# A change to a kernel

A Trainium2 kernel in raw Bass. Each change is traced through the code before it is run; then its result is given, and at the end why.

## The inputs

From the reference program:

~~~python
kernel_name = 'mk_prb_d2_jaxref_r8_4517a7'
~~~

The reference program's inputs, by name, type and shape:

~~~text
L0_attn_h: float32 [16, 256, 128]
L0_attn_Wqvk: float32 [128, 384]
L0_attn_Wo: float32 [128, 128]
L0_ffn_router_w: float32 [8, 128]
L0_ffn_router_b: float32 [8]
L0_ffn_W: float32 [8, 128, 256]
L0_ffn_V: float32 [8, 128, 256]
L0_ffn_W_out: float32 [8, 256, 128]
L1_attn_Wq: float32 [8, 16, 16]
L1_attn_Wk: float32 [8, 16, 16]
L1_attn_Wv: float32 [8, 16, 16]
L1_attn_W1: float32 [128, 128]
L1_attn_W2: float32 [128, 128]
L1_attn_gn_w: float32 [128]
L1_attn_gn_b: float32 [128]
L1_ffn_Wr: float32 [128, 8]
L1_ffn_br: float32 [8]
L1_ffn_W1: float32 [8, 128, 512]
L1_ffn_b1: float32 [8, 512]
L1_ffn_W2: float32 [8, 512, 128]
L1_ffn_b2: float32 [8, 128]
~~~

## The kernel

This version passes the check below. Parts that the changes do not touch are left out, as marked.

~~~python
from contextlib import ExitStack
import concourse.bass as bass
from concourse import mybir
F32 = mybir.dt.float32
F32R = mybir.dt.float32r
BF16 = mybir.dt.bfloat16
U32 = mybir.dt.uint32
ALU = mybir.AluOpType
ACT = mybir.ActivationFunctionType
AX = mybir.AxisListType
ds = bass.ds
P = 128
B, S, D = 16, 256, 128
N = B * S
NT = N // P
TB = S // P
EPS = 1e-5
H0, HD0 = 16, 8
# ... lines 19 to 31 left out
GH = 4
G0 = B * H0 // GH
G1 = B * H1 // GH
MIDDLE = 39
GPB0 = H0 // GH
RING = 8
# ... lines 38 to 41 left out
FIND = 21
COLLECTS = FIND + 2
# ... lines 44 to 46 left out
PAIRS = RING // 2
R0 = 6 * HD0
# ... lines 49 to 61 left out
def build(nc, a, out):
    ctx = ExitStack()
    with ctx:
        def sb(name, shape, dt=F32, where=ctx):
            return where.enter_context(nc.sbuf_tensor(name, shape, dt))
# ... lines 67 to 72 left out
        ident = sb("ident", [P, P])
# ... lines 74 to 79 left out
        before = sb("before", [P, P], BF16)
# ... lines 81 to 83 left out
        std = sb("std", [P, NT])
        rstd = sb("rstd", [P, NT])
        shift = sb("shift", [P, NT])
        w1_qk = [sb(f"w1_qk_{i}", [P, 2 * P]) for i in ("hi", "lo")]
        w1_p = [sb(f"w1_p_{i}", [P, PROJ1]) for i in ("hi", "lo")]
        w2_a = sb("w2_a", [P, D])
        gn_w = sb("gn_w", [P, D])
        gn_b = sb("gn_b", [P, 1])
        rb1 = sb("rb1", [P, E])
        b2 = sb("b2", [P, E])
        rank_e = sb("rank_e", [P, E])
        eps = sb("eps", [P, 1])
        warm = sb("warm", [P, 1])
        rb1_s = sb("rb1_s", [P, H1])
        gates = sb("gates", [P, NT, E])
        era = ExitStack()
        w1_raw = sb("w1_raw", [P, 2 * P + PROJ1], where=era)
        y_top = sb("y_top", [P, NT, D], where=era)
        v_all = sb("v_all", [P, NT, H0 + 1, HD0], where=era)
        logits0 = sb("logits0", [P, NT, E], where=era)
        w_q = sb("w_q", [P, P], where=era)
        w_k = sb("w_k", [P, P], where=era)
        w_vr = sb("w_vr", [P, D + E], where=era)
        rb0 = sb("rb0", [P, E], where=era)
        w_o = sb("w_o", [P, D], where=era)
        zero = sb("zero", [P, 512], where=era)
        places = sb("places", [P, P + 2 * NT + 1], where=era)
        w_up = sb("w_up", [P, E, 2, FH0], where=era)
        w_dn = sb("w_dn", [P, E, 2, D], where=era)
        picked = sb("picked", [P, 2, NT, E], where=era)
        r_a = sb("r_a", [P, 2, NT, E], where=era)
        r_b = sb("r_b", [P, 2, NT, E], where=era)
        r_s = sb("r_s", [P, 8, 2, NT], where=era)
        rank = sb("rank", [P, NT, E], where=era)
        chosen = sb("chosen", [P, NT, E], BF16, where=era)
        carry = sb("carry", [P, E, NT], where=era)
        tok_in = sb("tok_in", [P, ST], U32, where=era)
        tok_out = sb("tok_out", [P, ST], U32, where=era)
        tok = sb("tok", [P, 4, ST], where=era)
        found = sb("found", [P, 2, ST], where=era)
        which = sb("which", [P, 2, ST], where=era)
        p_both = sb("p_both", [P, 2, ST], where=era)
        p_slot = sb("p_slot", [P, ST], where=era)
        xn_rows = sb("xn_rows", [P, NT, XW], where=era)
        xn_flat = xn_rows.rearrange("p t c -> p (t c)")
        pick_p = xn_rows[:, :, D:XW].rearrange("p t c -> p c t")
        y_more = xn_flat[:, 0:NT * D].rearrange("p (t c) -> p t c", c=D)
        xg = xn_rows[:, 0:ST, :]
        xgT = xn_flat[:, ST * XW:ST * XW + SLOTS]
        y_sb = y_more[:, 0:ST, :]
        act_s = sb("act_s", [P, 2, FH0], where=era)
        act_t = sb("act_t", [P, 2, FH0], where=era)
# ... lines 136 to 142 stand in the diff
        q_st = sb("q_st", [P, PAIRS, GH, S], BF16, where=era)
        k_st = sb("k_st", [P, PAIRS, GH, S], BF16, where=era)
        qk_p = sb("qk_p", [P, 4, PARTS0, S], BF16, where=era)
        qk_rest = sb("qk_rest", [P, 2, 2, S], where=era)
        with ExitStack() as part:
            tables = sb("tables", [P, 2, P], where=part)
            stats = sb("stats", [P, 4, TB, 6], where=part)
            xT = sb("xT", [P, 2, S], where=part)
        with ExitStack() as part:
            stats1 = sb("stats1", [P, NT, 6], where=part)
            o_ring = sb("o_ring", [P, 2, S], where=part)
            probs = sb("probs", [P, HELD, 3, 512], where=part)
            in_tile = sb("in_tile", [P, 2 * NT, SLOT_TILES], BF16, where=part)
            of_tile = sb("of_tile", [P, 2 * NT, 2, SLOT_TILES], BF16, where=part)
            of_row = y_top.rearrange("p t d -> p (t d)").bitcast(BF16).rearrange("p (n r) -> p n r", r=SLOT_ROWS)
        era.close()
        era = ExitStack()
        x_hl = sb("x_hl", [P, 2, N], where=era)
        gT = sb("gT", [P, 2 * P], where=era)
        w1_h = sb("w1_h", [P, E, FH1], where=era)
        w1_l = sb("w1_l", [P, E, FH1], where=era)
        w_raw = sb("w_raw", [P, 2, FH1], where=era)
        w1_first = sb("w1_first", [P, FH1], where=era)
        with ExitStack() as part:
            gam = sb("gam", [P, 2, S], where=part)
            odd_rows = sb("odd_rows", [P, 1], where=part)
            v1 = sb("v1", [P, NT, D + E], where=part)
            sg = sb("sg", [P, NT, D], where=part)
            qk1 = sb("qk1", [P, B, 2, S], where=part)
            p1 = sb("p1", [P, NT, E], where=part)
            p1_s = sb("p1_s", [P, 3, NT], where=part)
            p1_x = sb("p1_x", [P, 2, NT, E], where=part)
            logits1 = p1_x[:, 1, :, :]
            order = sb("order", [P, NT, E, E], where=part)
            sc = sb("sc", [P, 3, GH, 3 * P], where=part)
            with ExitStack() as sub:
                xn1_ring = sb("xn1_ring", [P, 2, TB, D], where=sub)
            with ExitStack() as sub:
                v1_ring = sb("v1_ring", [P, 2, TB, H1, 2 * HD1], where=sub)
                q_odd = sb("q_odd", [P, 2, S], where=sub)
                o1 = sb("o1", [P, S], where=sub)
                ret = sb("ret", [P, 2, TB, D], where=sub)
                sq = sb("sq", [P, TB, D], where=sub)
                ss1, sd1, rs1 = (sb(n, [P, 2, TB, H1], where=sub) for n in ("ss1", "sd1", "rs1"))
                z = sb("z", [P, 2, TB, D], where=sub)
                zT = sb("zT", [P, 2, S], where=sub)
        with ExitStack() as part:
            acc = sb("acc", [P, BLK], where=part)
            w2_h = sb("w2_h", [P, E, FH1], where=part)
            gate_b = sb("gate_b", [P, E, BLK], where=part)
            yt = sb("yt", [P, 2, BLK], where=part)
            f_h = sb("f_h", [P, 4, BLK], where=part)
# ... lines 195 to 197 left out
        ps = ctx.enter_context(nc.psum_tensor("ps", [P, 8, 512], F32))
# ... lines 199 to 224 left out
        o_turned, wv_put, wv_mm = sem("o_turned"), sem("wv_put"), sem("wv_mm")
        inverted = sem("inverted")
        v_here = sem("v_here")
        rden_done = sem("rden_done")
        wvn_done, wo_mm, at_put, x_attn, x1_done = (sem(n) for n in ("wvn_done", "wo_mm", "at_put", "x_attn", "x1_done"))
# ... lines 230 to 257 left out
        def num(g): return g[0] * RING + g[1]
        def div(g, by): return g[0] * (RING // by) + g[1] // by
        def plus(g, k): return g[0], g[1] + k
        def at(g, size): return g[1] % size
        def known(g): return isinstance(g[0], int)
        def run_groups(slot, middle=None, tail=0):
            for n in range(G0 + tail):
# ... lines 265 to 280 left out
        def past(g, n):
            return not known(g) or num(g) >= n
        def due(g, after):
            if (g[1] - after) % 2 or not past(g, after) or known(g) and num(g) - after >= 2 * B:
                return None
            return div(plus(g, -after), 2)
        def within(g, total):
            return not known(g) or num(g) < total
# ... lines 289 to 321 left out
        LAST = G0 + TAIL0 - 1
# ... lines 323 to 333 left out
        ps_m = ps[0:2 * GH, 6, S:S + P]
        def ps_heads(t): return ps[:, 6, 2 * S - (t + 1) * P:2 * S - t * P]
        ps_tok = ps[:, 7, 0:S]
# ... lines 337 to 344 left out
        def _(sp):
# ... lines 346 to 363 left out
            def load_half(b, half, r, n):
                u = n // 2
                st, slot, step = ((k_st, 1, -1), (q_st, 4, 1))[n % 2]
                src = bass.AP(qk_parts.tensor, ((b * PARTS0 + slot) * P + (half * 2 + u) * GH) * S,
                              [[H0 * S, 3 * HD0], [step * P * S, 2], [1, GH * S]])
# ... lines 369 to 374 left out
            for u in range(2):
                sp.dma_start(k_st[u * HALF + R0:u * HALF + R0 + 1, :, :, :].rearrange("o r n t -> o (r n t)").rearrange("o (n t) -> o n t", t=P),
                             ones_h[0:PAIRS * GH * S // P, :]).then_inc(ones_row, 16)
# ... lines 378 to 389 left out
            def move_max(g):
                r = at(g, RING)
# ... lines 392 to 398 left out
            def clear(c):
                rows = y_tok.rearrange("(p r) d -> p (r d)", p=P).rearrange("p (c n k) -> p c n k", c=CLEARS, k=512)
                sp.dma_start(rows[:, c], zero[:, :].unsqueeze(1).broadcast_to([P, 2 * N * D // P // CLEARS // 512, 512])).then_inc(cleared, 16)
# ... lines 402 to 406 left out
            def slot(g):
                if within(plus(g, 2), G0):
                    move_max(plus(g, 2))
# ... lines 410 to 426 left out
                if g[1] % 2 == 1 and within(plus(g, 7), G0):
                    far = plus(g, 7)
                    sp.wait_ge(st_done, num(g) + 1)
                    if at(far, GPB0) == 0:
                        wait_stored(div(far, GPB0))
                    load_pair(div(far, GPB0), at(far, GPB0) // 2, at(far, RING) // 2)
# ... lines 433 to 458 left out
            def load_gate(j, e):
                sp.dma_start(gate_b[:, e, :], gate_rows[e:e + 1, ds(j * BLK, BLK)].broadcast_to([P, BLK])).then_inc(gate_in[e], 16)
# ... lines 461 to 483 left out
        def _(pool):
# ... lines 485 to 504 left out
            def add_router_bias():
                pool.wait_ge(late_in, LATE_IN * 16)
                pool.wait_ge(v_put, B + CREDIT)
                nc.gpsimd.tensor_tensor(logits0[:, :, :], v_all[:, :, H0, :], rb0[:, :].unsqueeze(1).broadcast_to(by_expert), ALU.add).then_inc(route_p, 1)
            add_router_bias()
            low0(B - 1, 3)
            def put_values(b, u):
                for t in range(TB):
                    last = nc.gpsimd.tensor_copy(v_ring[:, u, t, :, 0:HD0],
# ... lines 514 to 517 left out
            def weigh_best(c):
                pool.wait_ge(route_d, c + 1)
                nc.gpsimd.tensor_tensor(r_a[:, 1, :, :], r_a[:, 0, :, :], rank_e[:, :].unsqueeze(1).broadcast_to(by_expert), ALU.mult)\
# ... lines 521 to 529 left out
            def place_choices():
                pool.wait_ge(route_p, 5)
                both = [P, 2, NT, E]
                nc.gpsimd.tensor_tensor(r_a[:, :, :, :], picked[:, :, :, :], rank[:, :, :].unsqueeze(1).broadcast_to(both), ALU.mult).then_inc(route_p, 1)
            def mark_tiles(n):
                pool.wait_ge(tiles_marked, n + 1)
                some = slice(n * NT // 2, (n + 1) * NT // 2)
                nc.gpsimd.tensor_tensor(of_tile[:, some, 1, :], in_tile[:, some, :],
                                        places[:, P + some.start:P + some.stop].unsqueeze(2).broadcast_to([P, NT // 2, SLOT_TILES]), ALU.mult)\
# ... lines 539 to 556 left out
            def cut_off(tiles, done):
                nc.gpsimd.affine_select(tiles, tiles, pattern=[[0, GH], [1, P]], compare_op=ALU.is_ge, fill=0.0, base=0, channel_multiplier=-1)\
                  .then_inc(done, 1)
            def slot(g):
# ... lines 561 to 570 left out
                if within(g, G0):
                    pool.wait_ge(exp_done, num(g) + 1)
                    cut_off(probs[:, at(g, HELD), 1:3, :].rearrange("p c (h k) -> p (c h) k", h=2)[:, :, 0:P], early_cut)
                    cut_off(probs[:, at(g, HELD), 0, :].rearrange("p (h k) -> p h k", h=GH), late_cut)
                if g[1] % GPB0 == 2 and past(g, GPB0 + 2) and within(plus(g, GPB0 - 2), G0):
                    pool.wait_ge(pv_done, num(g) - 2)
                    put_values(div(plus(g, GPB0 - 2), GPB0), (g[1] // GPB0 + 1) % 2)
# ... lines 578 to 607 left out
            def step(b):
# ... lines 609 to 612 left out
                if b >= 1:
                    pool.wait_ge(z_a, b)
                    tiles = z[:, (b - 1) % 2, :, :]
                    nc.gpsimd.tensor_tensor(tiles, tiles, gn_w[:, :].unsqueeze(1).broadcast_to([P, TB, D]), ALU.mult).then_inc(z_b, 1)
# ... lines 617 to 629 left out
            for b in range(B + 1):
# ... lines 631 to 633 left out
                for k in ((0,), (1,), (2, 3), (4,), (5, 6), (7,))[b - 8] if 8 <= b < 14 else ():
                    pool.wait_ge(gates_done, k + 1)
                    tiles = slice(k * (NT // PARTS), (k + 1) * (NT // PARTS))
                    nc.gpsimd.tensor_tensor(order[:, tiles, :, :], order[:, tiles, :, :],
                                            p1[:, tiles, :].unsqueeze(2).broadcast_to([P, NT // PARTS, E, E]), ALU.mult).then_inc(gates_done, 1)
# ... lines 639 to 658 left out
        def _(act):
            for dst, name in ((ident[:, :], "ident"), (w_k[:, :], "w_k"), (w_q[:, :], "w_q"), (w_vr[:, :], "w_vr")):
# ... lines 661 to 693 left out
            def negate_max(g):
                act.wait_ge(mtr_done, num(g) + 1)
                if past(g, 4):
                    act.wait_ge(mrow_in[at(g, 4)], div(g, 4) * 16)
                nc.scalar.activation(m_neg[:, at(g, 4), :], ps_m, ACT.Copy, scale=-1.0).then_inc(mneg_done, 1)
            def evacuate(g):
                act.wait_ge(pv_done, num(g) + 1)
                if past(g, 2):
                    act.wait_ge(o_turned, num(g) - 1)
                nc.scalar.activation(o_ring[:, at(g, 2), :], ps_o, ACT.Copy).then_inc(o_evac, 1)
# ... lines 704 to 714 left out
            def slot(g):
                if within(plus(g, 2), G0):
                    negate_max(plus(g, 2))
                if past(g, 3) and within(plus(g, -3), G0):
                    evacuate(plus(g, -3))
# ... lines 720 to 723 left out
                if within(g, G0):
                    act.wait_ge(st_done, num(g) + 1)
                    if past(g, 3):
                        act.wait_ge(pv_done, num(g) - 2)
                    nc.scalar.activation(probs[:, at(g, HELD), :, :], ps[:, 3:6, :], ACT.Exp, scale=float(D) ** -0.5)\
# ... lines 729 to 731 left out
                if num(g) == G0:
                    deviation1(1, EARLY)
                if num(g) == G0 + 1:
                    act.wait_ge(rstd_ready, B + 2)
                    normalise(0, 0)
                if num(g) == G0 + 2:
                    normalise(1, 1)
                if num(g) == G0 + 3:
# ... lines 740 to 873 left out
        def _(dve):
# ... lines 875 to 884 left out
            def scale_of(b, v):
# ... lines 886 to 889 left out
                nc.vector.reciprocal(rstd[:, some], std[:, some]).then_inc(rstd_ready, 1)
                dve.wait_ge(rstd_ready, b + 1)
                nc.vector.scalar_tensor_tensor(out=shift[:, some].rearrange("p (v t) -> p v t", v=2), in0=ps_moments(v // 2)[:, :, :, 0], scalar=-1.0,
                                               in1=rstd[:, some].rearrange("p (v t) -> p v t", v=2), op0=ALU.mult, op1=ALU.mult).then_inc(rstd_ready, 1)
# ... lines 894 to 903 left out
            def parts0(b, v):
# ... lines 905 to 917 left out
                if isinstance(b, int) and b == B - 4:
                    dve.wait_ge(late_in, LATE_IN * 16)
                    for dst, src in ((ident_h, ident[:, :]), (mask_qk, tables[:, 0, :]), (before, tables[:, 1, :])):
# ... lines 921 to 937 left out
            def mark_best(c):
# ... lines 939 to 942 left out
                nc.vector.tensor_tensor(r_a[:, 0, :, :], here, best[c].unsqueeze(2).broadcast_to(by_expert), ALU.is_equal).then_inc(route_d, 1)
            def pick_first(c):
                dve.wait_ge(route_p, c + 2)
                then(nc.vector.tensor_reduce(lead[:, c, :], r_a[:, 1, :, :], AX.X, ALU.max))
                last = nc.vector.tensor_tensor(picked[:, c, :, :], r_a[:, 1, :, :], lead[:, c, :].unsqueeze(2).broadcast_to(by_expert), ALU.is_equal)
# ... lines 948 to 950 left out
                else:
                    then(last)
                    then(nc.vector.scalar_tensor_tensor(out=left, in0=picked[:, 0, :, :], scalar=-3e38, in1=logits0[:, :, :], op0=ALU.mult, op1=ALU.add))
# ... lines 954 to 958 left out
            def count_ahead():
# ... lines 960 to 962 left out
                nc.vector.tensor_tensor_scan(flat[1], carry[:, :, :].rearrange("p e t -> p (e t)"), flat[0], 0.0, ALU.mult, ALU.add).then_inc(route_d, 1)
# ... lines 964 to 970 left out
            def index_rows():
                then(nc.vector.scalar_tensor_tensor(out=row, in0=quarter, scalar=float(-SLOT_ROWS), in1=place, op0=ALU.mult, op1=ALU.add))
                then(nc.vector.scalar_tensor_tensor(out=tile_of, in0=lead, scalar=float(CAP // SLOT_ROWS), in1=quarter, op0=ALU.mult, op1=ALU.add))
            def mark_tiles(n):
                some = slice(n * NT // 2, (n + 1) * NT // 2)
                shape = [P, NT // 2, SLOT_TILES]
                nc.vector.tensor_tensor(in_tile[:, some, :], tile_of.rearrange("p c t -> p (c t)")[:, some].unsqueeze(2).broadcast_to(shape),
                                        places[:, CAP // SLOT_ROWS:CAP // SLOT_ROWS + SLOT_TILES].unsqueeze(1).broadcast_to(shape), ALU.is_equal).then_inc(tiles_marked, 1)
            def mark_rows(n):
                some = slice(n * 2 * NT // MARKS, (n + 1) * 2 * NT // MARKS)
                shape = [P, 2 * NT // MARKS, SLOT_ROWS]
                nc.vector.tensor_tensor(of_row[:, some, :], row.rearrange("p c t -> p (c t)")[:, some].unsqueeze(2).broadcast_to(shape),
                                        places[:, 0:SLOT_ROWS].unsqueeze(1).broadcast_to(shape), ALU.is_equal).then_inc(rows_marked, 1)
# ... lines 984 to 988 left out
            def index_out():
                dve.wait_ge(slots_put, 2)
                whole, empty, beyond, less = (tok[:, k, :] for k in range(4))
                then(nc.vector.scalar_tensor_tensor(out=whole, in0=found[:, 1, :], scalar=float(P), in1=found[:, 0, :], op0=ALU.mult, op1=ALU.add))
                nc.vector.tensor_scalar(empty, whole, 0.5, NOWHERE, ALU.is_lt, ALU.mult)
                then(nc.vector.tensor_scalar(beyond, whole, N + 0.5, float(N), ALU.is_gt, ALU.mult))
# ... lines 995 to 999 left out
            def take_weights():
                dve.wait_ge(expert_rows, ST * 16)
                nc.vector.tensor_tensor(p_both[:, 0, :], xg[:, :, D], which[:, 0, :], ALU.mult).then_inc(weighted, 1)
                nc.vector.tensor_tensor(p_both[:, 1, :], xg[:, :, D + 1], which[:, 1, :], ALU.mult).then_inc(weighted, 1)
                dve.wait_ge(weighted, 2)
                nc.vector.tensor_tensor(p_slot[:, :], p_both[:, 0, :], p_both[:, 1, :], ALU.add).then_inc(weighted, 1)
            def weigh_experts():
                dve.wait_ge(pick_e, 1)
                then(nc.vector.tensor_scalar(r_s[:, 2, 0, :], r_s[:, 1, 0, :], 1.0, None, ALU.add))
                then(nc.vector.reciprocal(pick_p[:, 0, :], r_s[:, 2, 0, :]))
                nc.vector.tensor_tensor(pick_p[:, 1, :], r_s[:, 1, 0, :], pick_p[:, 0, :], ALU.mult).then_inc(weights_here, 1)
            def centre_values():
                w_v = w1_raw[:, 2 * P:3 * P].rearrange("p (h d) -> p h d", h=H1)
                then(nc.vector.tensor_reduce(rb1_s[:, 0:H1], w_v, AX.X, ALU.add))
                then(nc.vector.scalar_tensor_tensor(out=w_v, in0=rb1_s[:, 0:H1].unsqueeze(2).broadcast_to([P, H1, HD1]), scalar=-1.0 / HD1,
                                                    in1=w_v, op0=ALU.mult, op1=ALU.add))
            def split_layer1(parts, src):
                hi, lo = parts
                then(nc.vector.tensor_copy(r32(hi[:, :]), src))
                nc.vector.tensor_tensor(r32(lo[:, :]), src, hi[:, :], ALU.subtract).then_inc(consts_ready, 1)
            def row_max(g):
                row_max_late(g)
                row_max_early(g)
            def row_max_early(g):
                dve.wait_ge(early_done, num(g) + 1)
                first = 3 if ahead_of_all(g) else 0
                nc.vector.tensor_reduce(m8[:, at(g, 2), :, 0], ps[:, first, :].rearrange("p (h k) -> p h k", h=GH), AX.X, ALU.max).then_inc(early_max, 1)
            def row_max_late(g):
                dve.wait_ge(late_done, num(g) + 1)
                if past(g, 2):
                    dve.wait_ge(mtr_done, num(g) - 1)
                first = 3 if ahead_of_all(g) else 0
                nc.vector.tensor_reduce(m8[:, at(g, 2), :, 1], ps[:, first + 1:first + 3, :].rearrange("p c (h k) -> p (c h) k", h=2),
                                        AX.X, ALU.max).then_inc(late_max, 1)
            row_max((0, 0))
            row_max((0, 1))
            def variance_of(tiles):
                dve.wait_ge(x1_done, tiles.stop)
                for t in range(tiles.start, tiles.stop):
                    nc.vector.bn_aggr(moments[:, t, :], stats1[:, t, :]).then_inc(moments_done, 1)
                dve.wait_ge(moments_done, NT + tiles.stop)
                nc.vector.tensor_scalar(var[:, tiles], moments[:, tiles, 1], EPS, None, ALU.add).then_inc(var_ready, 1)
            def stats_of(b):
                dve.wait_ge(x1_half, (b + 1) * 2)
                dve.wait_ge(x_attn, b + 1)
                for t in range(b * TB, (b + 1) * TB):
                    nc.vector.bn_stats(stats1[:, t, :], x[:, t, :]).then_inc(x1_done, 1)
            def slot(g):
                n = num(g)
                ahead_of_it = within(plus(g, 2), G0) and n != MIDDLE
                if ahead_of_it:
                    row_max_late(plus(g, 2))
                if n == COUNT:
# ... lines 1053 to 1060 stand in the diff
                    if attention_added(b) == n:
                        add_attention(b)
                if n == FIND + 1:
                    index_out()
                if n in (1, 2):
                    pick_first(n - 1)
                if n in (0, 1):
                    mark_best(n)
                if n == COUNT:
                    count_ahead()
                if n == COUNT + 2:
                    weigh_experts()
                if n == COUNT + 3:
                    index_in()
                if n == MARK - 1:
                    index_rows()
                if 0 <= n - MARK + 1 < 4:
                    mark_tiles(n - MARK + 1)
                if 0 <= n - ROWS_FROM < MARKS:
                    mark_rows(n - ROWS_FROM)
                for b in range(B):
                    if pair_counted(b) == n:
                        stats_of(b)
                if n == G0 - 2:
                    variance_of(EARLY)
                if n == G0:
                    shift_of(1, EARLY)
                if n == G0 + 4:
                    low_x(0, 0)
                if n == LAST:
                    variance_of(LATE)
                    low_x(1, 1)
            def shift_of(n, tiles):
                dve.wait_ge(std_ready, B // 2 + n)
                nc.vector.reciprocal(rstd[:, tiles], std[:, tiles]).then_inc(rstd_ready, 1)
                dve.wait_ge(rstd_ready, B + 2 * n - 1)
                nc.vector.scalar_tensor_tensor(out=shift[:, tiles], in0=moments[:, tiles, 0], scalar=-1.0, in1=rstd[:, tiles],
                                               op0=ALU.mult, op1=ALU.mult).then_inc(rstd_ready, 1)
# ... lines 1099 to 1114 stand in the diff
                    dve.wait_ge(x1_half, (b + 1) * 2)
                tiles = x[:, ds(b * TB, TB), :]
                nc.vector.tensor_tensor(tiles, tiles, ps_at0.rearrange("p (t c) -> p t c", t=TB), ALU.add).then_inc(x_attn, 1)
            def middle():
                row_max((0, MIDDLE + 2))
                take_weights()
                for e in range(E):
                    dve.wait_ge(sig_done, e + 1)
                    if e >= 1:
                        dve.wait_ge(gated, e)
                    nc.vector.tensor_tensor(act_t[:, :, :].rearrange("p c t -> p (c t)"), ps[:, 2 + e % 2, :],
                                            act_s[:, :, :].rearrange("p c t -> p (c t)"), ALU.mult).then_inc(gate_s, 1)
                    dve.wait_ge(gate_s, e + 1)
                    if e >= 2:
                        dve.wait_ge(down_mm, e - 1)
                    nc.vector.tensor_tensor(act_g[:, e % 2, :, :].rearrange("p c t -> p (c t)"), ps[:, e % 2, :],
                                            act_t[:, :, :].rearrange("p c t -> p (c t)"), ALU.mult).then_inc(gated, 1)
                    if e == 2:
                        centre_values()
                    if e == 3:
                        split_layer1(w1_qk, w1_raw[:, 0:2 * P])
                    if e == 4:
                        split_layer1(w1_p, w1_raw[:, 2 * P:])
            run_groups(slot, middle, TAIL0)
            dve.wait_ge(late_in, (LATE_IN + 2) * 16)
            def parts(b, v):
                u = v % 2
                dve.wait_ge(qk1_mm, b + 1)
                nc.vector.tensor_tensor(qk1[:, ds(b, 1), :, :].rearrange("p o c t -> p (o c) t"), ps_qk1(u).rearrange("p (c t) -> p c t", c=2),
                                        gam[:, :, :], ALU.mult).then_inc(qk1_put, 1)
                dve.wait_ge(sg_put, b + 1)
                nc.vector.tensor_copy(v1[:, ds(b * TB, TB), :], p1_both(u)[:, :, 0:D + E]).then_inc(lg1_put, 1)
                if more(b, 2):
                    low_x(b + 2, (v + 2) % 4)
            def step1(b, v):
                parts(b, v)
                if isinstance(b, int) and b == 3:
                    shift_of(2, LATE)
            run_sequences(dve, step1, peel=4)
            def normalise_heads(b):
                dve.wait_ge(sd_done, b + 1)
                if b >= 1:
                    dve.wait_ge(z_a, b)
                if b >= 2:
                    dve.wait_ge(zt_mm, b - 1)
                nc.vector.reciprocal(rs1[:, b % 2, :, :], sd1[:, b % 2, :, :]).then_inc(rden_done, 1)
                dve.wait_ge(rden_done, b + 1)
                nc.vector.tensor_tensor(z[:, b % 2, :, :].rearrange("p t (h d) -> p t h d", h=H1),
                                        ret[:, b % 2, :, :].rearrange("p t (h d) -> p t h d", h=H1),
                                        rs1[:, b % 2, :, :].unsqueeze(3).broadcast_to([P, TB, H1, HD1]), ALU.mult).then_inc(z_a, 1)
            def add_retention(b):
                dve.wait_ge(wo_mm, B + b + 1)
                tiles = x[:, b * TB:(b + 1) * TB, :]
                nc.vector.tensor_tensor(tiles, tiles, ps_at1.rearrange("p (t c) -> p t c", t=TB), ALU.add).then_inc(x_attn, 1)
# ... lines 1169 to 1173 left out
            def heads_step(s):
                if s < B:
                    dve.wait_ge(s1_done, s + 1)
                    for i in (2 * s, 2 * s + 1):
                        if i >= 3:
                            dve.wait_ge(pv1_done, i - 2)
                        nc.vector.tensor_tensor(sc[:, i % 3, :, 0:2 * P].rearrange("p h (j t) -> p h j t", t=P), diagonal(i % 2),
                                                upto[:, :].unsqueeze(1).unsqueeze(1).broadcast_to([P, GH, 2, P]), ALU.mult).then_inc(masked, 1)
# ... lines 1182 to 1208 left out
            def less_max():
                dve.wait_ge(lg1_put, B + CREDIT)
                then(nc.vector.tensor_tensor(logits1[:, :, :], v1[:, :, D:D + E], rb1[:, :].unsqueeze(1).broadcast_to(by_expert), ALU.add))
                then(nc.vector.tensor_reduce(p1_s[:, 0, :], logits1[:, :, :], AX.X, ALU.max))
                nc.vector.tensor_tensor(p1_x[:, 0, :, :], logits1[:, :, :], p1_s[:, 0, :].unsqueeze(2).broadcast_to(by_expert), ALU.subtract)\
                    .then_inc(pick_d, 1)
            def normalise_probs():
                dve.wait_ge(pick_e, 2)
                then(nc.vector.tensor_reduce(p1_s[:, 1, :], p1_x[:, 1, :, :], AX.X, ALU.add))
                then(nc.vector.reciprocal(p1_s[:, 2, :], p1_s[:, 1, :]))
                then(nc.vector.tensor_tensor(p1[:, :, :], p1_x[:, 1, :, :], p1_s[:, 2, :].unsqueeze(2).broadcast_to(by_expert), ALU.mult))
# ... lines 1220 to 1227 left out
            def compare(j):
                if j:
                    nc.vector.tensor_tensor(order[:, :, 0:j, j], p1[:, :, j:j + 1].broadcast_to([P, NT, j]), p1[:, :, 0:j], ALU.is_gt)
                last = nc.vector.tensor_tensor(order[:, :, j:E, j], p1[:, :, j:j + 1].broadcast_to([P, NT, E - j]), p1[:, :, j:E], ALU.is_ge)
# ... lines 1232 to 1239 left out
            def keep_experts():
# ... lines 1241 to 1243 left out
                nc.vector.tensor_tensor(gates[:, :, :], up_to, p1[:, :, :], ALU.mult).then_inc(gates_done, 1)
            run_steps(heads_step)
            def gate_expert(j, e):
# ... lines 1247 to 1255 left out
                nc.vector.scalar_tensor_tensor(out=acc[:, :] if e == 0 else yt[:, e % 2, :], in0=ps[:, 4 + e % 2, :], scalar=b2[:, e:e + 1],
                                               in1=gate_b[:, e, :], op0=ALU.add, op1=ALU.mult).then_inc(yv, 1)
# ... lines 1258 to 1281 left out
        def _(pe):
            def transposes0(b, v):
                pe.wait_ge(xn_ready, (b + 1) * TB)
                for t in range(TB):
                    last = nc.tensor.transpose(ps_t(v % 2)[:, t * P:(t + 1) * P], xn_rows[:, b * TB + t, 0:D], ident[:, :])
# ... lines 1287 to 1308 left out
            def keep_on(bank, n):
                for _ in range(n):
                    nc.tensor.matmul(ps[:, bank, :].rearrange("p (h k) -> p h k", h=GH), ident_h[:, :],
                                     mask_qk[:, :].unsqueeze(1).broadcast_to([P, GH, P]), start=True, stop=True, skip_group_check=True)
            def stacks(g, u, n, rows):
                r = at(g, RING)
# ... lines 1315 to 1317 left out
            def mask_early(g):
                if past(g, 2):
                    pe.wait_ge(early_max, before_it(g))
                nc.tensor.matmul(scores_at(g)(0).rearrange("p (h k) -> p h k", h=GH), ident_h[:, :],
                                 mask_qk[:, :].unsqueeze(1).broadcast_to([P, GH, P]), start=True, stop=False, skip_group_check=True)
            def mask_late(g):
                if past(g, 2):
                    pe.wait_ge(late_max, before_it(g))
                for c in (1, 2):
                    nc.tensor.matmul(scores_at(g)(c).rearrange("p (h k) -> p h k", h=2)[:, :, P:S], ident_h[:, :],
                                     mask_qk[:, :].unsqueeze(1).broadcast_to([P, 2, P]), start=True, stop=False, skip_group_check=True)
# ... lines 1329 to 1342 left out
            def scores_alone(g):
                if at(g, RING) % 2 == 0:
                    pe.wait_ge(stack_in[at(g, RING) // 2], div(g, RING) * 64 + 64)
# ... lines 1346 to 1358 left out
            def scores(g):
                far = plus(g, 3)
                both = within(far, G0)
                if both:
                    if at(far, RING) % 2 == 0:
                        pe.wait_ge(stack_in[at(far, RING) // 2], div(far, RING) * 64 + 64)
# ... lines 1365 to 1368 left out
                if past(g, 1):
# ... lines 1370 to 1373 left out
                pe.wait_ge(mrow_in[at(g, 4)], div(g, 4) * 16 + 16)
# ... lines 1375 to 1394 left out
            def turn_max(g):
                pe.wait_ge(late_max, num(g) + 1)
                pe.wait_ge(early_max, num(g) + 1)
                if past(g, 1):
                    pe.wait_ge(mneg_done, num(g))
                nc.tensor.transpose(ps_m, m8[:, at(g, 2), :, :].rearrange("p h t -> p (h t)"), ident[:, :]).then_inc(mtr_done, 1)
            def weigh(g):
                k, u, n = at(g, GPB0), at(g, RING) // GPB0, num(g) + 2
                pe.wait_ge(early_cut, num(g) + 1)
                if k == 0:
                    pe.wait_ge(v_here, div(g, GPB0) + 1)
                if past(g, 1):
                    pe.wait_ge(o_evac, num(g))
                pe.wait_ge(mneg_done, min(n + 3, G0))
                if n >= 8 and n % GPB0 < TB:
                    pe.wait_ge(wvn_done, (n - 8) // GPB0 * TB + (n % GPB0 + 1 if n < G0 else TB))
                for h in range(GH):
                    nc.tensor.matmul(ps_o[32 * h:32 * h + 2 * HD0, :], v_ring[:, u, 0, k * GH + h, :],
                                     probs[:, at(g, HELD), 1 + h // 2, h % 2 * S:(h % 2 + 1) * S],
                                     start=True, stop=False, skip_group_check=True)
                pe.wait_ge(late_cut, num(g) + 1)
                for h in range(GH):
                    last = nc.tensor.matmul(ps_o[32 * h:32 * h + 2 * HD0, P:S], v_ring[:, u, 1, k * GH + h, :],
                                            probs[:, at(g, HELD), 0, h * P:(h + 1) * P],
                                            start=False, stop=True, skip_group_check=True)
                last.then_inc(pv_done, 1)
            def count():
                pe.wait_ge(counted, 1)
                for n, lhs in enumerate((before, ones_h)):
                    last = nc.tensor.matmul(ps_count(n), lhs[:, :], chosen[:, :, :].rearrange("p t e -> p (t e)"), start=True, stop=True)
                last.then_inc(counted, 1)
            for n in range(3):
                if n == 1:
                    pe.wait_ge(qk_res, B + CREDIT)
                    pe.wait_ge(v_put, B + CREDIT)
                scores_alone((0, n))
                if n:
                    keep_on(7, 2)
                    turn_max((0, n - 1))
                    keep_on(7, 2)
            def slot(g):
                n, k = num(g), g[1] % GPB0
                if n == COUNT:
                    count()
                if n < 2:
                    keep_on(7, 3)
                if within(plus(g, 3), G0):
                    mask_late(plus(g, 3))
                if n < 2:
                    keep_on(7, 2)
                if n == FIND + 1:
                    pe.wait_ge(slots_put, 2)
                for b in range(B):
                    if attention_added(b) == n:
                        attention_out(b)
                    for t in range(TB):
                        if heads_turned(b, t) == n:
                            turn_heads(b, t)
# ... lines 1453 to 1459 stand in the diff
                if within(plus(g, 2), G0):
                    turn_max(plus(g, 2))
                if within(plus(g, 3), G0):
                    mask_early(plus(g, 3))
                if within(g, G0):
                    scores(g)
                if past(g, 2) and within(plus(g, -2), G0):
                    weigh(plus(g, -2))
                if n == G0 + 1:
                    pe.wait_ge(early_max, G0)
                    transposes(0, 0)
                if n == G0 + 3:
                    pe.wait_ge(late_max, G0)
                    transposes(1, 1)
                if n == LAST:
                    pe.wait_ge(consts_ready, 6)
                    pe.wait_ge(exp_done, G0)
            def transposes(b, u):
                pe.wait_ge(xn_second, (b + 1) * TB)
                pe.wait_ge(xl_put, b + 1)
                for t in range(TB):
                    last = nc.tensor.transpose(ps_t1(u)[:, t * P:(t + 1) * P], xn1_ring[:, u, t, :], ident[:, :])
                last.then_inc(tr_done, 1)
            def three(dst, lhs, rhs):
                for k, (i, j) in enumerate(((0, 0), (1, 0), (0, 1))):
                    last = nc.tensor.matmul(dst, r32(lhs[i]), r32(rhs[j]), start=(k == 0), stop=(k == 2))
                return last
            def products(b, v):
                u = v % 2
                pe.wait_ge(xl_put, b + 1 + CREDIT)
                rhs = [x_hl[:, i, b * S:(b + 1) * S] for i in range(2)]
                pe.wait_ge(qk1_put, b + 1)
                for c in range(2):
                    last = three(ps_qk1(u)[:, c * S:(c + 1) * S], [w[:, c * P:(c + 1) * P] for w in w1_qk], rhs)
                last.then_inc(qk1_mm, 1)
                pe.wait_ge(lg1_put, b + 1)
                if b == 1:
                    pe.wait_ge(x_attn, B)
                for t in range(TB):
                    last = three(ps_p1(u, t), [x_[:, t * P:(t + 1) * P] for x_ in rhs], [w[:, :] for w in w1_p])
                last.then_inc(p1_mm, 1)
            def find_slots():
                pe.wait_ge(rows_marked, MARKS)
                pe.wait_ge(tiles_known, 8)
                for n in range(2 * NT):
                    last = nc.tensor.matmul(ps_slots, of_row[:, n, :], of_tile[:, n, :, :].rearrange("p u c -> p (u c)"),
                                            start=(n == 0), stop=(n == 2 * NT - 1), skip_group_check=True)
# ... lines 1507 to 1527 stand in the diff
            def middle():
                n = MIDDLE
                pe.wait_ge(experts_in, 2 * E * 16)
                pe.wait_ge(expert_rows, ST * 16)
                pe.wait_ge(late_max, n + 3)
                pe.wait_ge(early_max, n + 3)
                pe.wait_ge(exp_done, n)
                for c in range(SLOTS // P):
                    last = nc.tensor.transpose(ps[:, c // 4, c % 4 * P:(c % 4 + 1) * P], xg[:, c, 0:D], ident[:, :])
                    if c % 4 == 3:
                        last.then_inc(xgt_mm, 1)
                pe.wait_ge(xgt_put, SLOTS // 512)
                def up(e):
                    if e >= 2:
                        pe.wait_ge(gated, e - 1)
                    for m, bank in ((0, e % 2), (1, 2 + e % 2)):
                        for c in range(2):
                            last = nc.tensor.matmul(ps[:, bank, c * CAP:(c + 1) * CAP], w_up[:, E - 1 - e, m, c * P:(c + 1) * P],
                                                    xgT[:, e * CAP:(e + 1) * CAP], start=True, stop=True)
                    last.then_inc(up_mm, 1)
                def down(e):
                    pe.wait_ge(gated, e + 1)
                    if e >= 2:
                        pe.wait_ge(y_put, e - 1)
                    for t in range(CAP // P):
                        for c in range(2):
                            last = nc.tensor.matmul(ps[:, 4 + e % 2, t * D:(t + 1) * D], act_g[:, e % 2, c, t * P:(t + 1) * P],
                                                    w_dn[:, E - 1 - e, c, :], start=(c == 0), stop=(c == 1))
                    last.then_inc(down_mm, 1)
                up(0)
                for e in range(E):
                    if e + 1 < E:
                        up(e + 1)
                    down(e)
                pe.wait_ge(y_put, E)
            run_groups(slot, middle, TAIL0)
            def step(b, v):
                products(b, v)
                if more(b, 2):
                    transposes(b + 2, v % 2)
            for b in range(B):
                step(b, b % 4)
            def scores1(s):
                pe.wait_ge(halved, s + 1)
                if s == 0:
                    pe.wait_ge(qk1_put, B + CREDIT)
                pe.wait_ge(masked, 2 * s)
                pe.wait_ge(copied, 2 * s)
                def product(k, h):
                    odd, key, query = ((0, 1, 1), (0, 0, 0), (1, 1, 1), (1, 0, 0), (0, 0, 1), (1, 0, 1))[k]
                    rows = slice(32 * h, 32 * h + (2 * HD1 if odd else HD1))
# ... lines 1579 to 1590 left out
            def weigh1(s, k):
# ... lines 1592 to 1599 left out
                for h in range(GH):
                    nc.tensor.matmul(ps_o1[32 * h:32 * h + 32, :], v1_ring[:, s % 2, 0, 2 * h + k, :], sc[:, (2 * s + k) % 3, h, P:3 * P],
                                     start=(k == 0), stop=False, skip_group_check=True)
                for h in range(GH):
# ... lines 1604 to 1606 left out
            def turn1(b):
# ... lines 1608 to 1610 left out
                for t in range(TB):
                    last = nc.tensor.transpose(ps_r1[:, t * P:(t + 1) * P], o1[:, t * P:(t + 1) * P], ident[:, :])
                last.then_inc(turned1, 1)
            def turn_z(b):
# ... lines 1615 to 1618 left out
                for t in range(TB):
                    last = nc.tensor.transpose(ps_zt[:, t * P:(t + 1) * P], z[:, b % 2, t, :], ident[:, :])
# ... lines 1621 to 1646 left out
            def step(s):
# ... lines 1648 to 1658 left out
                if s == B + 2:
                    pe.wait_ge(gates_done, PARTS + 2)
                    pe.wait_ge(x_attn, 2 * B - 2)
                    for c in range(2):
                        last = nc.tensor.transpose(ps_o1[:, c * P:(c + 1) * P],
                                                   gates[:, c * NT // 2:(c + 1) * NT // 2, :].rearrange("p t e -> p (t e)"), ident[:, :])
# ... lines 1665 to 1690 left out
            def turn_sum(j):
# ... lines 1692 to 1694 left out
                for t in range(TPB):
                    last = nc.tensor.transpose(ps[:, 6, t * P:(t + 1) * P], acc[:, t * P:(t + 1) * P], ident[:, :])
# ... lines 1697 to 1718 left out
def prepare(inputs, np):
    i = {k: np.ascontiguousarray(v) for k, v in inputs.items()}
    at = np.arange(P)
    tables = np.zeros((P, 2, P), np.float32)
    tables[:, 0, :] = np.where(at[None, :] > at[:, None], np.float32(NEG), np.float32(0))
    tables[:, 1, :] = (at[:, None] < at[None, :])
# ... lines 1725 to 1728 left out
    def rows(v):
        return np.ascontiguousarray(np.broadcast_to(v, (P,) + v.shape))
    def by_depth(w):
        return np.ascontiguousarray(w.reshape(P, 2, 2, 2, 2, HD0).transpose(0, 5, 1, 3, 2, 4).reshape(P, P))
# ... lines 1733 to 1738 left out
    return {
        "h": np.ascontiguousarray(i["L0_attn_h"].reshape(NT, P, D).transpose(1, 0, 2)),
        "ident": np.eye(P, dtype=np.float32),
        "tables": tables,
        "upto": (at[:, None] <= at[None, :]).astype(np.float32),
# ... lines 1744 to 1748 left out
        "places": np.concatenate([rows(at), rows(np.arange(2 * NT)), at[:, None] + 1], axis=1).astype(np.float32),
# ... lines 1750 to 1759 left out
        "odd_rows": (at[:, None] // HD1 % 2).astype(np.float32),
        "w1_e": np.concatenate([i["L1_ffn_b1"][None], i["L1_ffn_W1"].transpose(1, 0, 2)[1:]], axis=0),
        "w1_first": np.concatenate([np.zeros((1, E, FH1), np.float32), np.broadcast_to(i["L1_ffn_W1"][:, 0], (P - 1, E, FH1))], axis=0),
# ... lines 1763 to 1765 left out
~~~

## The check

Each version is built for the chip and then run in the instruction-level simulator with its race detector on. The run must end, and the outputs must be finite and agree with the reference within bounds. A version can fail by a data race, a semaphore race, a deadlock, NaN or inf, wrong values, a read of memory that it has not written, or a refusal by the build. The simulator fills memory that was never written with NaN and refuses most reads of bytes that still belong to an earlier tile.

## Change 1, to the kernel above

~~~diff
--- before.py
+++ after.py
@@ -136,7 +136,7 @@
         act_g = sb("act_g", [P, 2, 2, FH0], where=era)
         wv_tok = sb("wv_tok", [P, 2, TB, D], where=era)
         wvn = sb("wvn", [P, 2, S], where=era)
-        rden = sb("rden", [P, 2, TB, GH], where=era)
+        rden = sb("rden", [P, 2, TB, 2 * GH], where=era)
         v_ring = sb("v_ring", [P, 2, TB, H0, 2 * HD0], where=era)
         m8 = sb("m8", [P, 2, GH, TB], where=era)
         m_neg = sb("m_neg", [2 * GH, 4, P], BF16, where=era)
@@ -1053,8 +1053,8 @@
                     take_counts()
                 if ahead_of_it:
                     row_max_early(plus(g, 2))
-                if n >= 4 and within(plus(g, -4), G0):
-                    divide(plus(g, -4))
+                if n >= 5 and n % 2 == 1 and within(plus(g, -5), G0):
+                    divide_pair(plus(g, -5))
                 if n == FIND:
                     take_slots()
                 for b in range(B):
@@ -1099,16 +1099,16 @@
             def low_x(b, v):
                 dve.wait_ge(xh_put, b + 1)
                 nc.vector.tensor_tensor(r32(x_hl[:, 1, ds(b * S, S)]), ps_t1(v % 2), x_hl[:, 0, ds(b * S, S)], ALU.subtract).then_inc(xl_put, 1)
-            def divide(g):
-                k, u = at(g, GPB0), at(g, RING) // GPB0
-                dve.wait_ge(o_turned, num(g) + 1)
+            def divide_pair(g):
+                k, u, n = at(g, GPB0), at(g, RING) // GPB0, num(g) // 2
+                dve.wait_ge(o_turned, num(g) + 2)
                 if k == 0 and past(g, 8):
                     dve.wait_ge(wv_mm, 2 * div(g, GPB0) - 2)
-                heads = ps_tok.rearrange("p (t h r) -> p t h r", t=TB, h=GH)
-                nc.vector.reciprocal(rden[:, at(g, 2), :, :], heads[:, :, :, HD0]).then_inc(inverted, 1)
-                dve.wait_ge(inverted, num(g) + 1)
-                nc.vector.tensor_tensor(wv_tok[:, u, :, k * GH * HD0:(k + 1) * GH * HD0].rearrange("p t (h d) -> p t h d", h=GH),
-                                        heads[:, :, :, 0:HD0], rden[:, at(g, 2), :, :].unsqueeze(3).broadcast_to([P, TB, GH, HD0]), ALU.mult).then_inc(wv_put, 1)
+                heads = ps_tok.rearrange("p (t h r) -> p t h r", t=TB, h=2 * GH)
+                nc.vector.reciprocal(rden[:, n % 2, :, :], heads[:, :, :, HD0]).then_inc(inverted, 1)
+                dve.wait_ge(inverted, n + 1)
+                nc.vector.tensor_tensor(wv_tok[:, u, :, k * GH * HD0:(k + 2) * GH * HD0].rearrange("p t (h d) -> p t h d", h=2 * GH),
+                                        heads[:, :, :, 0:HD0], rden[:, n % 2, :, :].unsqueeze(3).broadcast_to([P, TB, 2 * GH, HD0]), ALU.mult).then_inc(wv_put, 1)
             def add_attention(b):
                 dve.wait_ge(wo_mm, b + 1)
                 if b > 12:
@@ -1453,7 +1453,7 @@
                 if n == COUNT:
                     pe.wait_ge(counted, 3)
                 if n == FIND:
-                    pe.wait_ge(wv_put, FIND - 4)
+                    pe.wait_ge(wv_put, (FIND - 4) // 2)
                     find_slots()
                 if past(g, 4) and within(plus(g, -4), G0):
                     turn_out(plus(g, -4))
@@ -1507,21 +1507,22 @@
                 last.then_inc(slots_mm, 1)
             def turn_out(g):
                 pe.wait_ge(o_evac, num(g) + 1)
-                if past(g, 1):
-                    pe.wait_ge(wv_put, num(g))
+                if g[1] % 2 == 0 and past(g, 2):
+                    pe.wait_ge(wv_put, num(g) // 2)
                 if g[1] % GPB0 == 3 and past(g, 7):
                     pe.wait_ge(x_attn, div(plus(g, -7), GPB0) + 1)
                 for t in range(TB):
-                    last = nc.tensor.transpose(ps_tok[:, t * P:(t + 1) * P], o_ring[:, at(g, 2), t * P:(t + 1) * P], ident[:, :])
+                    last = nc.tensor.matmul(ps_tok.rearrange("p (t k c) -> p t k c", t=TB, k=2)[:, t, g[1] % 2, :], o_ring[:, at(g, 2), t * P:(t + 1) * P],
+                                            ident[:, :].rearrange("p (h k r) -> p h k r", k=2, r=2 * HD0)[:, :, 0, :], start=True, stop=True)
                 last.then_inc(o_turned, 1)
             def turn_heads(b, t):
-                pe.wait_ge(wv_put, b * GPB0 + GPB0)
+                pe.wait_ge(wv_put, (b + 1) * GPB0 // 2)
                 if heads_turned(b, t) >= G0 - 2:
                     pe.wait_ge(o_evac, min(heads_turned(b, t) - 2, G0))
                 nc.tensor.transpose(ps_heads(t if b >= B - 2 else 0), wv_tok[:, b % 2, t, :], ident[:, :]).then_inc(wv_mm, 1)
             def attention_out(b):
                 pe.wait_ge(wvn_done, TB * (b + 1))
-                pe.wait_ge(wv_put, min(4 * b + 6, G0))
+                pe.wait_ge(wv_put, min(2 * b + 3, G0 // 2))
                 for t in range(TB):
                     last = nc.tensor.matmul(ps_at0[:, t * P:(t + 1) * P], wvn[:, b % 2, t * P:(t + 1) * P], w_o[:, :], start=True, stop=True)
                 last.then_inc(wo_mm, 1)
~~~

### Trace

Step 1. The hunks, in order.
- `rden` grows from [P,2,TB,GH] to [P,2,TB,2*GH], 64 more bytes per partition.
- DVE `slot`: `divide(g-4)` in every slot becomes `divide_pair(g-5)` in odd slots from 5. It touches `o_turned`, `inverted`, `wv_put`, `ps_tok` (bank 7, columns 0:256), `rden` and `wv_tok`.
- PE at FIND: the `wv_put` wait goes from 17 to 8.
- `divide_pair` counts pairs and reads eight heads of 16 columns per token tile.
- `turn_out`: a matmul against 64 identity columns replaces the transpose, with a `wv_put` wait only for even groups.
- `turn_heads` and `attention_out`: their `wv_put` thresholds are halved.

Step 2. Layout of the turned tile. `turn_out` writes column t*128 + parity*64 + h*16 + r. The reader's `"p (t h r)"` with h=8 has r=16, so the head is parity*4+h. The identity view (h=4, k=2, r=16) at k=0 selects rows 32h..32h+15, exactly the rows `weigh` writes through `ps_o[32 * h:32 * h + 2 * HD0]`. Data is at r 0:8 and the denominator at r=8. The output goes to `wv_tok` columns k*32..(k+2)*32 for k=0 or 2, which is 64 columns. The mapping is right.

Step 3. Is the new matmul legal? Both operands are fp32 in SBUF, the output is 64 fp32 columns in one bank, and the moving pattern has two free dimensions of 4×16 against one run of 64 in the output. The element counts agree. The Trainium skill does not say that the shapes must match dimension by dimension, so no refusal follows here.

Step 4. Could a real product spread NaN? It contracts all 128 rows of `o_ring`, including rows 32h+16..32h+31, which `weigh` does not write. `evacuate` copies them from `ps_o`. Whether earlier phases left finite values there depends on omitted lines, so this remains open and carries no verdict.

Step 5. Reuse of `ps_tok`. Pair 0: `turn_out(0)` in PE slot 4 and `turn_out(1)` in slot 5; DVE slot 5 waits `o_turned` >= 2 and puts `wv_put` at 1. `turn_out(2)` in slot 6 waits `wv_put` >= 1. The odd group needs nothing further, since the even one's wait precedes it on PE. Middle: groups 34 and 35 are divided in slot 39, and `turn_out(36)` waits 18 = pairs 0..17. Last: groups 62 and 63 are divided in slot 67, which exists because slot G0+4 = 68 is used. `wv_put` ends at 32. No cycle appears here.

Step 6. `rden` and `inverted`. Pair n uses half n%2 and waits `inverted` >= n+1, after n+1 reciprocals. The next writer of the same half is two pairs later. Before it, `o_turned` for the even group required `wv_put` past the previous pairs, so the old read is complete.

Step 7. `turn_heads(b,t)` waits 2(b+1) pairs = groups through 4b+3, matching the old threshold. `wv_tok` reuse keeps `wv_mm` >= 2*div-2 at k==0; k=2 follows it in order. That closes by count.

Step 8. FIND = 21. The old 17 meant every turned group was divided. The new 8 covers groups 0..15, while group 16 was turned in slot 20 and still sits in `ps_tok`. Does `find_slots` destroy it? The location of `ps_slots` is omitted. In the old order, PE ran `find_slots` and then `turn_out(17)` while DVE took slots only after `divide(17)`, so overlap of the bytes used would already have lost the slots. They must be disjoint. DVE cannot read pair 8 until `o_turned` >= 18, after `find_slots` on PE, and `take_slots` follows that divide.

Step 9. Which slot holds `attention_out(b)`? The old wait was `min(4 * b + 6, G0)`, needing group 4b+5 divided, whose turn was in slot 4b+9; so the slot is at least 4b+10. `turn_out(4b+7)` in slot 4b+11 waits `x_attn` >= b+1. Were `attention_added(b)` equal to 4b+11, DVE's `divide(4b+7)` would precede `add_attention(b)` and the old kernel would deadlock. Hence `attention_added(b)` = 4b+10 for b = 0..14. The new threshold 2b+3 covers groups through 4b+5, done in DVE slot 4b+9, so `attention_out` does not hang.

Step 10. Where is `ps_at0`? Its definition is omitted. Two printed waits tie it to `ps_tok`: `attention_out` waits for divides that read `ps_tok`, beyond the heads it needs, and `turn_out` of group 4b+7 waits for `x_attn`, incremented by the read of `ps_at0`. `ps_tok` takes columns 0:256 of bank 7 and `ps_at0` is 256 wide. The waits fit an upper half of bank 7 and keep PE and DVE out of that bank together.

Step 11. Is that exclusion intact in slot 4b+10? Take b=0, slot 10. PE runs `attention_out(0)`, increments `wo_mm`, then runs `turn_out(6)`, waiting `o_evac` >= 7 and now `wv_put` >= 3, already met by `attention_out(0)`. It writes bank 7, columns 0:64 and 128:192. It has no `x_attn` wait, since 6 % 4 is 2. On DVE the old slot 10 ran `divide(6)` before `add_attention(0)`; its `o_turned` >= 7 placed the read of `ps_at0` after `turn_out(6)`. Slot 10 is even, so no `divide_pair` runs, and `add_attention(0)` waits `wo_mm` >= 1 alone before reading.

Step 12. Does another line restore the order? DVE's `row_max_late(12)` and `row_max_early(12)` wait on score matmuls issued earlier. `wo_mm` fires before `turn_out(6)`. `o_evac` 7 comes from ACT, which does not wait for `x_attn` there. Nothing printed orders the PE write and the DVE read. The PSUM rule is that two engines in one bank and quadrant at once collide even on disjoint columns, and here both use all 128 partitions. The same gap recurs at slots 14, 18 and on to 66.

Step 13. Forecast. The threshold conversions and layout close. The lost `o_turned` wait before `add_attention` leaves bank 7 shared by PE writes and DVE reads from slot 10 on, and both become ready right after `attention_out`. The NaN question of step 4 is only possible. The most likely first failure is a PSUM bank conflict; the main doubt is the omitted definition of `ps_at0`.

Verdict before the run: it fails with a data race (chance of passing: 14 in 100).

### Result

The version failed with a data race.

~~~text
PsumBankConflict: PSUM bank conflict (core 0): DVE READ(ps) and the earlier PE WRITE(ps) both use PSUM bank 7, partitions 0-31, and nothing orders them: the earlier instruction is PE instruction #435 and engine DVE is only synchronized with PE instructions through #433.
Prior Instruction I-5981 :  PE Matmult out=[dt.float32@ps_set+3712:[[4096, 128], [1, 64]]] in=[dt.float32@ident_set:[[128, 128], [32, 4], [1, 16]], dt.float32@o_ring_set+128:[[512, 128], [1, 128]]] start_tensor_calc=True stop_tensor_calc=True tile_size=(128, 128) tile_position=(0, 0)  update:S[o_turned]++1
Current Instruction I-3789 : DVE TensorTensor wait:S[wo_mm]>=1 out=[dt.float32@x_set:[[4096, 128], [1, 256]]] in=[dt.float32@x_set:[[4096, 128], [1, 256]], dt.float32@ps_set+3840:[[4096, 128], [1, 256]]] op=AluOpType.add  update:S[x_attn]++1
~~~

## Trying a fix

Steps 11 and 12 found this fault. Offsets 3712 and 3840 are columns 128 and 256 of bank 7: PE #435 is the second token tile of `turn_out(4b+6)`, while `wo_mm` orders DVE only through #433. `add_attention` must regain the lost `o_turned` wait, 4b+7, capped at G0.

~~~diff
--- before.py
+++ after.py
@@ -1112,4 +1112,5 @@
             def add_attention(b):
                 dve.wait_ge(wo_mm, b + 1)
+                dve.wait_ge(o_turned, min(4 * b + 7, G0))
                 if b > 12:
                     dve.wait_ge(x1_half, (b + 1) * 2)
~~~

The read of `ps_at0` now follows `turn_out(4b+6)`, and `turn_out(4b+7)` already waits for `x_attn`. The new wait sits in the slot where `divide(4b+6)` had it, so no cycle appears; for b = 15 `attention_out` already needs all 64 turns. What remains is a second fault: NaN from the unwritten rows of step 4, or an order lost in another even slot. Neither is settled by printed lines, so some doubt stays. Chance of passing: 80 in 100.

The patched version passed the check.

The run confirms that the added `o_turned` wait clears the reported conflict and that the version is accepted with no second fault; it was not run on a chip. The patch cures the fault and keeps division by pairs. It gives up only the overlap of `add_attention(b)` with `turn_out(4b+6)`, an order that the passing kernel already had. The forecast's slot for the wait rests on step 9's inference of `attention_added`, whose definition is left out.

## Why change 1 failed

The deciding rule is the Trainium skill's PSUM page: two engines must not use one bank and quadrant at once, even at disjoint columns. Before the change, `divide(6)` ran ahead of `add_attention(0)` in the same DVE slot, and its `o_turned` wait protected the later read too. A chip raises `PSUM_COLLISION` when such accesses overlap, and can return wrong data.

The trace in hindsight. Step 11 decided it, with the right pair and the right lost wait, and step 12 holds with it.

Steps 9 and 10 inferred the slot 4b+10 and the place of `ps_at0`, because both definitions are left out. The message confirms the upper half of bank 7; the slot itself is not printed in it. Step 12 leaned on partly printed score waits, and the message bears it out, since it finds no order between the two accesses.

The patched version keeps the 64-column matmul and the lowered FIND wait. The doubts of steps 3 and 4 (operand shapes, NaN from unwritten rows) and of step 8 are therefore settled for the build and the simulator only.

To carry over. When a change makes a per-slot PSUM read run in only some slots, list the waits that go with it, and check whether a later read on the same engine relied on one of them to stay out of a bank and quadrant that PE is writing, disjoint columns included.
